# A change to a kernel

A Trainium2 kernel in raw Bass. Each change is traced through the code before it is run; then its result is given, and at the end why.

## The inputs

From the reference program:

~~~python
kernel_name = 'mk_audio_tower_d1_tok_audfeat256_r4_e70821'
~~~

The reference program's inputs, by name, type and shape:

~~~text
x: float32 [64, 250, 128]
L0_tok_kernel: float32 [3, 128, 64]
L0_tok_bias: float32 [64]
L0_tok_beta: float32 [64]
L0_tok_moving_mean: float32 [64]
L0_tok_moving_var: float32 [64]
L0_attn_w_qkv: float32 [192, 64]
L0_attn_b_qkv: float32 [192]
L0_attn_w_proj: float32 [64, 64]
L0_attn_b_proj: float32 [64]
L0_attn_scale: float32 []
L0_attn_riem_scale: float32 []
L0_attn_grassman_scale: float32 []
L0_attn_bn_gamma: float32 [24]
L0_attn_bn_beta: float32 [24]
L0_attn_bn_mean: float32 [24]
L0_attn_bn_var: float32 [24]
L0_attn_conv_w: float32 [8, 24]
L0_attn_conv_b: float32 [8]
L0_ffn_W1: float32 [64, 256]
L0_ffn_b1: float32 [256]
L0_ffn_Wg: float32 [256, 8]
L0_ffn_bg: float32 [8]
L0_ffn_Wd: float32 [8, 256, 64]
L0_ffn_bd: float32 [8, 64]
~~~

## The kernel

This version passes the check below. Parts that the changes do not touch are left out, as marked.

~~~python
from contextlib import ExitStack
import numpy as np
import concourse.bass as bass
from concourse import mybir
F32 = mybir.dt.float32
F32R = mybir.dt.float32r
BF16 = mybir.dt.bfloat16
ALU = mybir.AluOpType
ACT = mybir.ActivationFunctionType
AX = mybir.AxisListType
H, D = 8, 8
C = H * D
# ... lines 13 to 15 left out
N = TIN - TAPS + 1
NT = N // 2
XT = TIN // 2
PW = 2 * N
E = 8
HID = 256
FT = 3
# ... lines 23 to 30 left out
def audio_tower(nc, x, w65, w128, wqk, fbias, vbias, kconv, chan, wall, wbias, mixw, mixbn, cw, cbn, consts, out):
# ... lines 32 to 36 left out
    with ExitStack() as ctx:
        def sb(name, shape, dt=F32, stack=ctx):
            return stack.enter_context(nc.sbuf_tensor(name, shape, dt))
        def sem(name):
            return ctx.enter_context(nc.semaphore(name))
# ... lines 42 to 45 left out
        ps = ctx.enter_context(nc.psum_tensor("ps", [128, 8, 512], F32))
# ... lines 47 to 64 left out
        with ExitStack() as st:
# ... lines 66 to 93 left out
            urgent_loaded, small_loaded = sem("urgent_loaded"), sem("small_loaded")
            a_early, a_late = sem("a_early"), sem("a_late")
            a_sqrt, late_sqrt, a_ones = sem("a_sqrt"), sem("late_sqrt"), sem("a_ones")
            wb_moved = sem("wb_moved")
            x_in = [sem("x_in_even"), sem("x_in_odd")]
            xT_ready, xs_ready, y_ready = sem("xT_ready"), sem("xs_ready"), sem("y_ready")
            ysc_ready, hg_ready, h_kept = sem("ysc_ready"), sem("hg_ready"), sem("h_kept")
            sum_ready, mean_ready, zc_ready = sem("sum_ready"), sem("mean_ready"), sem("zc_ready")
            zsq_ready, ssq_ready, var_ready = sem("zsq_ready"), sem("ssq_ready"), sem("var_ready")
            std_ready, rstd_ready, z_ready = sem("std_ready"), sem("rstd_ready"), sem("z_ready")
            zT_ready, zh_ready, zl_ready = sem("zT_ready"), sem("zh_ready"), sem("zl_ready")
            qk_ready, qkt_ready = sem("qk_ready"), sem("qkt_ready")
            gram_ready, graw_ready = sem("gram_ready"), sem("graw_ready")
            zt_out = [sem("zt_out_even"), sem("zt_out_odd")]
            top_out = [sem("top_out_even"), sem("top_out_odd")]
            gram_out = [sem("gram_out_even"), sem("gram_out_odd")]
# ... lines 110 to 127 left out
            with nc.Block() as block:
# ... lines 129 to 216 left out
                def _(act):
# ... lines 218 to 229 left out
                    def keep_h(g, par):
                        act.wait_ge(hg_ready, g + 1)
                        nc.scalar.copy(h_all[:, bass.ds(8 * g, 8), :], hg[:, par]).then_inc(h_kept, 1)
# ... lines 233 to 235 left out
                    def squares(g, par):
# ... lines 237 to 239 left out
                        nc.scalar.activation(zsq[:, par], zc[:, par], ACT.Square).then_inc(zsq_ready, 1)
                    def split_z(g, par):
# ... lines 242 to 244 left out
                        nc.scalar.copy(zh[:, par], ps[:, ZT_BANK, 0:4 * NT]).then_inc(zh_ready, 1)
                    def keep_qk(g, par):
# ... lines 247 to 250 left out
                        for k in range(2):
                            nc.scalar.copy(qkt[:, par, 4 * k:4 * k + 4, :],
                                           ps[0:NT, QK_BANK + k, :].rearrange("p (t c) -> p t c", t=4)
                                           ).then_inc(qkt_ready, 1)
                    def keep_gram(g, par):
# ... lines 256 to 258 left out
                        nc.scalar.copy(graw[:, par], ps[:, G_BANK, :].rearrange("p (b c) -> p b c", b=4)
# ... lines 260 to 384 left out
        FEATURES, FINISH = 10, 4
# ... lines 386 to 388 left out
        T_BANK, O_BANK, SIDE = 4, 6, 7
        T_Q1, T_Q2, T_Q3, T_V, T_G1, T_G2, T_G3, T_K1, T_K2, T_K3 = range(FEATURES)
        PROLOGUE = (T_Q1, T_Q2, T_Q3, T_V, T_K1, T_K2, T_K3, T_G1, T_G2, T_G3)
# ... lines 392 to 401 left out
                k = s - FEATURES
                finish(task_base(p) + k + (0 if last else FEATURES), k, p - 1, 1 - par)
        def steps(p, s, do):
            for k in STEPS_AT[s % 4]:
                do(p, (s // 4 + 1) * TILES + k)
        def tile_of(p, k):
            n = TILES * UNITS * p + k
            shift, k = divmod(k, TILES * UNITS)
            unit, k = divmod(k, TILES)
            exists = n >= 0 and n < ALL_TILES if isinstance(n, int) else True
            return n, exists, shift, unit, k // FT, k % FT
        ON_POOL = (0, 2, 3, 5)
        def is_on_pool(k):
            return k % TILES in ON_POOL
        def lows(p, k, on_pool):
            share = len(ON_POOL) if on_pool else TILES - len(ON_POOL)
            return share * (UNITS * p + k // TILES) + sum(is_on_pool(j) == on_pool for j in range(k % TILES + 1))
        def pairs(eng, prologue, slot, epilogue):
            prologue()
            for s in range(NS):
                slot(0, 0, s, True, False)
            with eng.Fori(0, NP // 2 - 1) as i:
                for par, p in ((1, 2 * i + 1), (0, 2 * i + 2)):
                    for s in range(NS):
                        slot(p, par, s, False, False)
            for s in range(NS):
                slot(NP - 1, 1, s, False, True)
            epilogue()
        with ExitStack() as st:
            zs = sb("zs", [128, 2, PW], F32R, stack=st)
            qa = sb("qa", [128, PW], stack=st)
            ga = sb("ga", [128, PW], stack=st)
            qs = sb("qs", [128, PW], F32R, stack=st)
            mbh = sb("mbh", [128, 2, 6, C], F32R, stack=st)
            mbl = sb("mbl", [128, 2, 6, C], F32R, stack=st)
            fq = sb("fq", [128, 2, FT, PW], stack=st)
            fg = sb("fg", [128, 2, FT, PW], stack=st)
            kx = sb("kx", [128, 2, PW], stack=st)
            fkh = sb("fkh", [128, 2, FT, PW], F32R, stack=st)
            fkl = sb("fkl", [128, 2, FT, PW], F32R, stack=st)
            fx = sb("fx", [128, 4, PW], stack=st)
            Fh = sb("Fh", [128, 2, UH, FT, PW], F32R, stack=st)
            Fl = sb("Fl", [128, 2, UH, FT, PW], F32R, stack=st)
            prob = sb("prob", [NT, 2, UH, N], stack=st)
            probT = sb("probT", [NT, 2, 2, OG, N], stack=st)
            nmax = sb("nmax", [NT, 2, UH], stack=st)
            nms = sb("nms", [NT, 2, UH], stack=st)
            ebias = sb("ebias", [NT, 2, UH], stack=st)
            vx = sb("vx", [NT, 2, 4, H, VW], stack=st)
            oT = sb("oT", [128, 2, 2, PW], stack=st)
            rden = sb("rden", [NT, 2 * H], stack=st)
            otok = sb("otok", [NT, 4, C], stack=st)
            oc = sb("oc", [C + 1, PW], stack=st)
            hn = sb("hn", [NT, 4, C], stack=st)
            hc = sb("hc", [NT, 4, C], stack=st)
            stat2 = sb("stat2", [NT, 4, 4], stack=st)
            GP = 2 * G16
            def carver(space):
                taken = [0]
                def carve(*shape):
                    at, n = taken[0], int(np.prod(shape))
                    taken[0] += n
                    names = "abc"[:len(shape)]
                    return space[:, at:at + n].rearrange(f"p ({' '.join(names)}) -> p {' '.join(names)}",
                                                         **dict(zip(names, shape)))
                return carve
            carve = carver(fg[:].rearrange("p a f n -> p (a f n)"))
            gw = carve(GP, D, 2 * D)
            gl, av = carve(GP, D, D), carve(GP, D, D)
            ri = carve(GP, D, D)
            fac, piv, rs, sg, sn = [carve(GP, D) for _ in range(5)]
            ss = carve(G16, D)
            carve = carver(fx[:].rearrange("p a n -> p (a n)"))
            q8 = carve(GP, D, D)
            tmp = carve(GP, D, D)
            mc = carve(B, 12)
            carve = carver(fq[:, 1].rearrange("p f n -> p (f n)"))
            mm_, mt = carve(G16, D, D), carve(G16, D, D)
            b_in, top_in, b_step, b_sqrt = sem("b_in"), sem("top_in"), sem("b_step"), sem("b_sqrt")
            m_out, m_in, m_wrap = sem("m_out"), sem("m_in"), sem("m_wrap")
# ... lines 482 to 488 stand in the diff
            lo_ready = {True: sem("lo_on_pool"), False: sem("lo_on_dve")}
            l_ready, nmax_ready, nms_ready, ebias_ready = (
                sem("l_ready"), sem("nmax_ready"), sem("nms_ready"), sem("ebias_ready"))
            exp_done, t_ready, pt_ready = sem("exp_done"), sem("t_ready"), sem("pt_ready")
            o_ready, oT_ready, rden_ready = sem("o_ready"), sem("oT_ready"), sem("rden_ready")
            hsum_ready, mean2_ready, h2_kept = sem("hsum_ready"), sem("mean2_ready"), sem("h2_kept")
            hc_ready, hsq_ready, hssq_ready, var2_ready = (
                sem("hc_ready"), sem("hsq_ready"), sem("hssq_ready"), sem("var2_ready"))
            var2_kept = sem("var2_kept")
            with nc.Block() as block:
                @block.sync
                def _(sp):
                    def load(q, par):
                        for k in range(2):
                            dst = zs[C * k:C * k + C, par].bitcast(F32).rearrange("c (b t n) -> c b t n", b=2, t=2)
                            for t in range(2):
                                sp.dma_start(dst[:, :, t, :], zt_dram[bass.ds(q, 1), k, t].rearrange("a c b n -> (a c) b n")
                                             ).then_inc(zs_in[par], 16)
                    for k in range(2):
                        blocks = gram_dram[k].rearrange("b r c -> (b r c)").rearrange("(m s) -> m s", s=D * C + D)
                        for g in range(G16):
                            sp.dma_start(gl[:, 2 * g + k],
                                         blocks[128 * g:128 * g + 128, 0:D * C].rearrange("m (i c) -> m i c", c=C)[:, :, 0:D]
                                         ).then_inc(b_in, 16)
                    load(0, 0)
                    load(1, 1)
                    sp.wait_ge(b_step, M_DONE)
                    sp.dma_start(m_dram.rearrange("(g b) h i j -> (b h) g (i j)", b=16),
                                 mm_[:].rearrange("p g i j -> p g (i j)")).then_inc(m_out, 16)
                    sp.wait_ge(m_out, 16)
                    for half in range(2):
                        sp.dma_start(mc[half * C:(half + 1) * C, :, 0:D],
                                     m_dram.rearrange("b h i j -> (h i) b j")).then_inc(m_in, 16)
                    sp.wait_ge(side_ready, FEATURES)
                    load(2, 0)
                    sp.wait_ge(side_ready, 2 * FEATURES)
                    load(3, 1)
                    with sp.Fori(0, NP // 2 - 2) as i:
                        for par in range(2):
                            p = 2 * i + par + 1
                            sp.wait_ge(side_ready, 2 * FEATURES + (FEATURES + FINISH) * (p - 1) + FEATURES)
                            load(p + 3, par)
                @block.tensor
                def _(pe):
                    def feature(count, k, q, par):
                        if k == T_Q1:
                            pe.wait_ge(zs_in[par], 32 * q + 64 - 32 * par)
                        if k == T_G1:
                            pe.wait_ge(mb_ready, q + 1)
                            pe.wait_ge(qs_ready, q + 1)
                        pe.wait_ge(side_free, count)
                        if k in (T_Q1, T_Q2, T_Q3, T_K1, T_K2, T_K3):
                            at = V_Q + 128 * (k - T_Q1) if k <= T_Q3 else V_K + 128 * (k - T_K1)
                            pe.matmul(ps[:, SIDE, 0:PW], whi[:, at:at + 128], zs[:, par], start=True, stop=False)
                            mm = pe.matmul(ps[:, SIDE, 0:PW], wlo[:, at:at + 128], zs[:, par], start=False, stop=True)
                        elif k in (T_G1, T_G2, T_G3):
                            n = 2 * (k - T_G1)
                            for b in range(2):
                                for m in (mbh, mbl):
                                    mm = pe.matmul(ps[:, SIDE, b * N:(b + 1) * N],
                                                   m[:, b, n:n + 2, :].rearrange("p s c -> p (s c)"),
                                                   qs[:, b * N:(b + 1) * N], start=m is mbh, stop=m is mbl)
                        else:
                            for t in range(4):
                                for m in (whi, wlo):
                                    mm = pe.matmul(ps[0:NT, SIDE, t * C:(t + 1) * C], zs[:, par, t * NT:(t + 1) * NT],
                                                   m[:, V_V:V_V + C], start=m is whi, stop=m is wlo)
                        mm.then_inc(side_ready, 1)
                    def finish(count, k, q, par):
                        if k == 0:
                            pe.wait_ge(oT_ready, 2 * q + 2)
                        pe.wait_ge(side_free, count)
                        if k < 2:
                            for t in range(2):
                                for og in range(2):
                                    at = (2 * t + og) * 128
                                    mm = pe.transpose(ps[0:NT, SIDE, at:at + 128],
                                                      oT[:, par, og, k * N + t * NT:k * N + (t + 1) * NT], ident[:])
                        elif k == 2:
                            for b in range(2):
                                mm = pe.transpose(ps[:, SIDE, b * NT:(b + 1) * NT],
                                                  otok[:, 2 * b:2 * b + 2, :].rearrange("p t c -> p (t c)"), ident[0:NT, 0:NT])
                        else:
                            for t in range(4):
                                mm = pe.matmul(ps[0:NT, SIDE, t * C:(t + 1) * C], oc[:, t * NT:(t + 1) * NT],
                                               w[:, W_P:W_P + C], start=True, stop=True)
                        mm.then_inc(side_ready, 1)
                    def scores(s, par, o):
                        u, b, t = s // 4, s // 2 % 2, s % 2
                        dst = ps[0:NT, s % 4, o * N:(o + 1) * N]
                        terms = [(F_, k_, ft) for F_, k_ in ((Fh, fkh), (Fh, fkl), (Fl, fkh)) for ft in range(FT)]
                        for n, (F_, k_, ft) in enumerate(terms):
                            mm = pe.matmul(dst, F_[:, u % 2, o, ft, b * N + t * NT:b * N + (t + 1) * NT],
                                           k_[:, par, ft, b * N:(b + 1) * N], start=n == 0, stop=n == len(terms) - 1)
                        return mm
                    def turn(S, tb):
                        pe.wait_ge(exp_done, S + 1)
                        if not (isinstance(S, int) and S < 2):
                            pe.wait_ge(pt_ready, S - 1)
                        for mt in range(2):
                            for o in range(UH):
                                at = (UH * mt + o) * NT
                                mm = pe.transpose(ps[0:NT, T_BANK + tb, at:at + NT],
                                                  prob[:, tb, o, mt * NT:(mt + 1) * NT], ident[0:NT, 0:NT])
                        mm.then_inc(t_ready, 1)
                    def values(G, S, og, b, par):
                        pe.wait_ge(pt_ready, S + 1)
                        if b == 0:
                            pe.wait_ge(oT_ready, G)
                        for mt in range(2):
                            for j in range(OG):
                                mm = pe.matmul(ps[SLOT * j:SLOT * j + VW, O_BANK, b * N:(b + 1) * N],
                                               vx[:, par, 2 * b + mt, OG * og + j, :], probT[:, b, mt, j, :],
                                               start=mt == 0, stop=mt == 1)
                        if b == 1:
                            mm.then_inc(o_ready, 1)
                    def slot(p, par, s, first, last):
                        S = NS * p + s
                        u = s // 4
                        if s == 0:
                            pe.wait_ge(kl_ready, FT * p + FT)
                        if s % 4 == 0:
                            for on_pool, lo in lo_ready.items():
                                pe.wait_ge(lo, lows(p, TILES * u + FT - 1, on_pool))
                        if not (first and s < 4):
                            pe.wait_ge(exp_done, S - 3)
                        scores(s, par, 0)
                        slot_task(p, par, s, first, last, feature, finish)
                        if s % 4 == 0:
                            for on_pool, lo in lo_ready.items():
                                pe.wait_ge(lo, lows(p, TILES * u + TILES - 1, on_pool))
                        if s in (0, 2) and not first:
                            values(2 * p - 1, S - 3, 1, s // 2, 1 - par)
                        if s in (8, 10):
                            values(2 * p, S - 3, 0, (s - 8) // 2, par)
                        scores(s, par, 1).then_inc(l_ready, 1)
                        if not (first and s < 2):
                            turn(S - 2, s % 2)
                    def prologue():
                        pe.wait_ge(filled, 4)
                        for n, k in enumerate(PROLOGUE):
                            feature(n, k, 0, 0)
                    def epilogue():
                        turn(NS * NP - 2, 0)
                        values(2 * NP - 1, NS * NP - 3, 1, 0, 1)
                        turn(NS * NP - 1, 1)
                        values(2 * NP - 1, NS * NP - 1, 1, 1, 1)
                        for k in range(FINISH):
                            finish(task_base(NP - 1) + FINISH + k, k, NP - 1, 1)
                    pairs(pe, prologue, slot, epilogue)
                @block.scalar
                def _(act):
                    def scaled(p, k, par):
                        n, exists, shift, u, o, ft = tile_of(p, k)
                        if not exists:
                            return
                        if not (isinstance(n, int) and n < 4):
                            act.wait_ge(lo_ready[is_on_pool(k - 4)], lows(p, k - 4, is_on_pool(k - 4)))
                        head = UH * u + o
                        nc.scalar.activation(fx[:, k % 4], fq[:, (par + shift) % 2, ft, :], ACT.Copy,
                                             scale=mix[:, 0, ft, head:head + 1]).then_inc(part_ready, 1)
                    def feature(count, k, q, par):
                        if k not in (T_Q1, T_K1, T_G1):
# ... lines 652 to 667 stand in the diff
                            for t in range(2):
                                ins = nc.scalar.copy(oc[0:C, :].rearrange("c (b t n) -> c b t n", b=2, t=2)[:, :, t, :],
                                                     ps[t * C:(t + 1) * C, SIDE, 0:N].rearrange("c (b n) -> c b n", b=2))
                            ins.then_inc(side_free, 1)
                    def center_squares(q):
                        act.wait_ge(hc_ready, q + 1)
                        act.wait_ge(h2_kept, q + 1)
                        nc.scalar.activation(hn[:], hc[:], ACT.Square).then_inc(hsq_ready, 1)
                    def exps(S, sp_, bank):
                        act.wait_ge(ebias_ready, S + 1)
                        if not (isinstance(S, int) and S < 2):
                            act.wait_ge(t_ready, S - 1)
                        for o in range(UH):
                            ins = nc.scalar.activation(prob[:, sp_, o, :], ps[0:NT, bank, o * N:(o + 1) * N],
                                                       ACT.Exp, bias=ebias[:, sp_, o:o + 1])
                        ins.then_inc(exp_done, 1)
                    def copy_turned(S, s):
                        act.wait_ge(t_ready, S + 1)
                        u, b, t = s // 4, s // 2 % 2, s % 2
                        j = UH * (u % 2)
                        nc.scalar.copy(probT[:, b, :, j:j + UH, t * NT:(t + 1) * NT],
                                       ps[0:NT, T_BANK + s % 2, 0:2 * UH * NT].rearrange("p (m o n) -> p m o n", m=2, o=UH)
                                       ).then_inc(pt_ready, 1)
                    def copy_out(G, par, og):
                        act.wait_ge(o_ready, G + 1)
                        nc.scalar.copy(oT[:, par, og, :], ps[:, O_BANK, 0:PW]).then_inc(oT_ready, 1)
                    def slot(p, par, s, first, last):
                        S = NS * p + s
                        if s == 10 and not last:
                            act.wait_ge(side_free, task_base(p) + T_G3 + 1)
                        steps(p, s, lambda p, k: scaled(p, k + 1, par))
                        if not (first and s == 0):
                            exps(S - 1, (s - 1) % 2, (s - 1) % 4)
                        if s == 3 and not first:
                            copy_out(2 * p - 1, 1 - par, 1)
                        if s == 11:
                            copy_out(2 * p, par, 0)
                        slot_task(p, par, s, first, last, feature, finish)
                        if not first and s == FEATURES + FINISH:
                            center_squares(p - 1)
                        if not (first and s < 2):
                            copy_turned(S - 2, (s - 2) % NS)
                    def prologue():
                        for k in range(2):
                            for g in range(G16):
                                rows = top_dram[k, :, 16 * g:16 * g + 16].rearrange("i b (h j) -> (b h) i j", h=H)
                                act.dma_start(av[:, 2 * g + k], rows).then_inc(top_in, 16)
                        for n, k in enumerate(PROLOGUE):
                            if k == T_G1:
                                act.wait_ge(b_step, PIVOTS_DONE)
                                nc.scalar.activation(rs[:], piv[:], ACT.Sqrt).then_inc(b_sqrt, 1)
                            feature(n, k, 0, 0)
                        act.wait_ge(side_free, FEATURES)
                        for n in range(-1, 7):
                            scaled(0, n + 1, 0)
                    def epilogue():
                        exps(NS * NP - 1, 1, 3)
                        copy_turned(NS * NP - 2, NS - 2)
                        copy_turned(NS * NP - 1, NS - 1)
                        copy_out(2 * NP - 1, 1, 1)
                        for k in range(FINISH):
                            finish(task_base(NP - 1) + FINISH + k, k, NP - 1, 1)
                        center_squares(NP - 1)
                    pairs(act, prologue, slot, epilogue)
                @block.gpsimd
                def _(pool):
                    gp = nc.gpsimd
                    def low(p, k, par):
                        n, exists, shift, u, o, ft = tile_of(p, k)
                        if exists and is_on_pool(k):
                            pool.wait_ge(hi_ready, n + 1)
                            gp.tensor_tensor(Fl[:, u % 2, o, ft, :], fx[:, k % 4], Fh[:, u % 2, o, ft, :].bitcast(F32),
                                             ALU.subtract).then_inc(lo_ready[True], 1)
                    def expand(q, third):
                        pieces = [(dst, src, rows, n, sh) for dst, src, rows in ((mbh, mch, 128), (mbl, mcl, C))
                                  for n, sh in enumerate((0, 0, 1, 2, 3, 4))]
                        for dst, src, rows, n, sh in pieces[4 * third:4 * third + 4]:
                            ins = gp.tensor_tensor(
                                dst[0:rows, :, n, :].rearrange("p b (h j) -> p b h j", h=H),
                                src[:].bitcast(F32)[:, bass.ds(2 * q, 2), sh:sh + D].unsqueeze(2)
# ... lines 748 to 750 left out
                            ins.then_inc(mb_ready, 1)
                    def bias(S, sp_, u):
                        pool.wait_ge(nmax_ready, S + 1)
                        sh = shift_o[:, UH * u:UH * u + UH]
                        gp.tensor_tensor(nms[:, sp_], nmax[:, sp_], sh, ALU.subtract).then_inc(nms_ready, 1)
                        pool.wait_ge(nms_ready, S + 1)
                        if not (isinstance(S, int) and S < 2):
                            pool.wait_ge(exp_done, S - 1)
                        gp.tensor_tensor(ebias[:, sp_], nms[:, sp_], sh, ALU.add).then_inc(ebias_ready, 1)
                    def feature(count, k, q, par):
                        if k in (T_K2, T_K3):
                            for n, ft in ((0, 2), (1, 0)) if k == T_K2 else ((2, 1),):
                                pool.wait_ge(kh_ready, FT * q + n + 1)
                                gp.tensor_tensor(fkl[:, par, ft, :], kx[:, n % 2], fkh[:, par, ft, :].bitcast(F32),
                                                 ALU.subtract).then_inc(kl_ready, 1)
                    def slot(p, par, s, first, last):
                        S = NS * p + s
                        steps(p, s, lambda p, k: low(p, k - 1, par))
                        bias(S, s % 2, s // 4)
                        if s < 3 and not last:
                            expand(p + 1, s)
                        slot_task(p, par, s, first, last, feature, lambda *_: None)
                        if not first and s == FEATURES + FINISH - 1:
                            center(p - 1)
                        if not first and s == NS - 1:
                            keep_variance(p - 1)
                    def center(q):
                        pool.wait_ge(mean2_ready, q + 1)
                        gp.tensor_tensor(hc[:], hn[:], stat2[:, 1, :].unsqueeze(2).broadcast_to([NT, 4, C]),
                                         ALU.add).then_inc(hc_ready, 1)
                        gp.tensor_copy(h_all[:, bass.ds(4 * q, 4), :], hn[:]).then_inc(h2_kept, 1)
                        gp.tensor_copy(mean2[:, bass.ds(4 * q, 4)], stat2[:, 1, :])
                    def keep_variance(q):
                        pool.wait_ge(var2_ready, q + 1)
                        gp.tensor_copy(var2[:, bass.ds(4 * q, 4)], stat2[:, 3, :]).then_inc(var2_kept, 1)
                    def prologue():
                        for n, k in enumerate(PROLOGUE):
                            feature(n, k, 0, 0)
                        pool.wait_ge(m_wrap, 3)
                        for third in range(3):
                            expand(0, third)
                        for n in range(0, 7):
                            low(0, n - 1, 0)
                    def epilogue():
                        center(NP - 1)
                        keep_variance(NP - 1)
                    pairs(pool, prologue, slot, epilogue)
                @block.vector
                def _(dve):
                    nv = nc.vector
                    def mixed(p, k, par):
                        n, exists, shift, u, o, ft = tile_of(p, k)
                        if exists:
                            dve.wait_ge(part_ready, n + 1)
                            head = UH * u + o
                            nv.scalar_tensor_tensor(out=fx[:, k % 4], in0=fg[:, (par + shift) % 2, ft, :],
                                                    scalar=mix[:, 1, ft, head:head + 1], in1=fx[:, k % 4],
                                                    op0=ALU.mult, op1=ALU.add).then_inc(mixed_ready, 1)
                    def high(p, k, par):
                        n, exists, shift, u, o, ft = tile_of(p, k)
                        if exists:
                            dve.wait_ge(mixed_ready, n + 1)
                            nv.tensor_copy(Fh[:, u % 2, o, ft, :], fx[:, k % 4]).then_inc(hi_ready, 1)
                    def low(p, k, par):
                        n, exists, shift, u, o, ft = tile_of(p, k)
                        if exists and not is_on_pool(k):
                            dve.wait_ge(hi_ready, n + 1)
                            nv.tensor_tensor(Fl[:, u % 2, o, ft, :], fx[:, k % 4], Fh[:, u % 2, o, ft, :].bitcast(F32),
                                             ALU.subtract).then_inc(lo_ready[False], 1)
                    def step(p, k, par):
                        mixed(p, k, par)
                        low(p, k - 2, par)
                        high(p, k - 1, par)
                    def split_k(q, par, n, ft):
                        nv.tensor_copy(fkh[:, par, ft, :], kx[:, n % 2]).then_inc(kh_ready, 1)
                    def feature(count, k, q, par):
                        found = {T_Q2: (fq[:, par, 0, :], qa, 1), T_Q3: (fq[:, par, 1, :], qa, 2),
                                 T_G2: (fg[:, par, 0, :], ga, None), T_G3: (fg[:, par, 1, :], ga, None),
                                 T_K2: (kx[:, 1, :], qa, FT + 1), T_K3: (kx[:, 0, :], qa, FT + 2)}.get(k)
                        if found:
# ... lines 831 to 836 stand in the diff
                                nv.tensor_tensor(dst, ps[:, SIDE, 0:PW], src[:], ALU.mult).then_inc(side_free, 1)
                            else:
                                nv.scalar_tensor_tensor(out=dst, in0=ps[:, SIDE, 0:PW], scalar=fb[:, bias:bias + 1],
                                                        in1=src[:], op0=ALU.add, op1=ALU.mult).then_inc(side_free, 1)
                        if k == T_Q2:
                            nv.tensor_tensor(qs[C:], qa[C:], qs[C:].bitcast(F32), ALU.subtract).then_inc(qs_ready, 1)
                        if k == T_K2:
                            split_k(q, par, 0, 2)
                        if k in (T_K2, T_K3):
                            dve.wait_ge(side_free, count + 1)
                            split_k(q, par, k - T_K1, k - T_K2)
                        if k == T_V:
                            dve.wait_ge(side_ready, count + 1)
                            nv.tensor_tensor(vx[:, par, :, :, 0:D],
                                             ps[0:NT, SIDE, 0:4 * C].rearrange("p (t h d) -> p t h d", t=4, h=H),
                                             vb[:].rearrange("p (h d) -> p h d", h=H).unsqueeze(1)
                                             .broadcast_to([NT, 4, H, D]), ALU.add).then_inc(side_free, 1)
                    def finish(count, k, q, par):
                        if k < 2:
                            dve.wait_ge(side_ready, count + 1)
                            v = ps[0:NT, SIDE, :].rearrange("p (a v) -> p a v", v=SLOT)
                            nv.reciprocal(rden[:].unsqueeze(2), v[:, :, D:D + 1]).then_inc(rden_ready, 1)
                            dve.wait_ge(rden_ready, 2 * q + k + 1)
                            nv.tensor_tensor(otok[:, 2 * k:2 * k + 2, :].rearrange("p t (h d) -> p (t h) d", h=H), v[:, :, 0:D],
                                             rden[:].unsqueeze(2).broadcast_to([NT, 2 * H, D]), ALU.mult
                                             ).then_inc(side_free, 1)
                        if k == 3:
                            dve.wait_ge(side_ready, count + 1)
                            nv.tensor_tensor(hn[:], h_all[:, bass.ds(4 * q, 4), :],
                                             ps[0:NT, SIDE, 0:4 * C].rearrange("p (t c) -> p t c", c=C),
                                             ALU.add).then_inc(side_free, 1)
                            dve.wait_ge(side_free, count + 1)
                            nv.tensor_reduce(stat2[:, 0, :], hn[:], AX.X, ALU.add).then_inc(hsum_ready, 1)
                            dve.wait_ge(hsum_ready, q + 1)
                            nv.tensor_scalar(stat2[:, 1, :], stat2[:, 0, :], -1.0 / C, None, ALU.mult
                                             ).then_inc(mean2_ready, 1)
                    def variance(q):
                        dve.wait_ge(hsq_ready, q + 1)
                        nv.tensor_reduce(stat2[:, 2, :], hn[:], AX.X, ALU.add).then_inc(hssq_ready, 1)
                        dve.wait_ge(hssq_ready, q + 1)
                        nv.tensor_scalar(stat2[:, 3, :], stat2[:, 2, :], 1.0 / C, LN_EPS, ALU.mult, ALU.add
                                         ).then_inc(var2_ready, 1)
                    def row_max(S, sp_, bank):
                        dve.wait_ge(l_ready, S + 1)
                        if not (isinstance(S, int) and S < 2):
                            dve.wait_ge(nms_ready, S - 1)
                        nv.tensor_reduce(nmax[:, sp_], ps[0:NT, bank, 0:PW].rearrange("p (o n) -> p o n", o=UH),
                                         AX.X, ALU.max, negate=True).then_inc(nmax_ready, 1)
                    def slot(p, par, s, first, last):
                        S = NS * p + s
                        steps(p, s, lambda p, k: step(p, k, par))
                        slot_task(p, par, s, first, last, feature, finish)
                        if not first and s == NS - 1:
                            variance(p - 1)
                        row_max(S, s % 2, s % 4)
                    def grassmann():
                        steps = [0]
                        def link(ins):
                            steps[0] += 1
                            ins.then_inc(b_step, 1)
                            dve.wait_ge(b_step, steps[0])
                        link(nv.tensor_copy(gw[:, :, :, D:], eye8[:].rearrange("p (i j) -> p i j", i=D)
                                            .unsqueeze(1).broadcast_to([128, GP, D, D])))
                        dve.wait_ge(b_in, 16 * GP)
                        link(nv.tensor_copy(gw[:, :, :, 0:D], gl[:]))
                        for d in range(D - 1):
                            n = D - 1 - d
                            cols = slice(d + 1, d + 1 + D)
                            link(nv.reciprocal(piv[:, :, d:d + 1], gw[:, :, d, d:d + 1]))
                            link(nv.tensor_tensor(fac[:, :, 0:n], gw[:, :, d + 1:, d],
                                                  piv[:, :, d:d + 1].broadcast_to([128, GP, n]), ALU.mult))
                            link(nv.tensor_tensor(tmp[:, :, 0:n, :],
                                                  fac[:, :, 0:n].unsqueeze(3).broadcast_to([128, GP, n, D]),
                                                  gw[:, :, d:d + 1, cols].broadcast_to([128, GP, n, D]), ALU.mult))
                            link(nv.tensor_tensor(gw[:, :, d + 1:, cols], gw[:, :, d + 1:, cols], tmp[:, :, 0:n, :],
                                                  ALU.subtract))
                            if d >= 2:
                                feature(d - 2, PROLOGUE[d - 2], 0, 0)
                        link(nv.tensor_copy(piv[:], gw[:].rearrange("p g i j -> p g (i j)")[:, :, 0:128:17]))
                        assert steps[0] == PIVOTS_DONE, steps[0]
# ... lines 917 to 966 left out
                    def prologue():
# ... lines 968 to 972 left out
                        for n, k in enumerate(PROLOGUE):
                            if k in (T_G1, T_G2, T_G3):
# ... lines 975 to 984 left out
        with ExitStack() as st:
# ... lines 986 to 988 left out
            z2t = sb("z2t", [C + 1, 2, PW], stack=st)
            hid = sb("hid", [128, 2, 2, PW], stack=st)
            hidh = sb("hidh", [128, 2, 2, PW], F32R, stack=st)
            hidl = sb("hidl", [128, 2, 2, PW], F32R, stack=st)
# ... lines 993 to 1003 left out
            wl_in, d_std, d_rstd, d_ones, wl_ready = sem("wl_in"), sem("d_std"), sem("d_rstd"), sem("d_ones"), sem("wl_ready")
            zs2_ready, z2_ready, z2T_ready, z2t_ready = (
                sem("zs2_ready"), sem("z2_ready"), sem("z2T_ready"), sem("z2t_ready"))
            hid_ready, gelu_done, hidh_ready = sem("hid_ready"), sem("gelu_done"), sem("hidh_ready")
            hidl_ready = [sem("hidl_dve_ready"), sem("hidl_pool_ready")]
            y2_ready, y2_free, halved, added = sem("y2_ready"), sem("y2_free"), sem("halved"), sem("added")
            gexp_ready, gsum_ready, prob_ready, scaled_y = (
                sem("gexp_ready"), sem("gsum_ready"), sem("prob_ready"), sem("scaled_y"))
            d_pick, res_ready, stored = sem("d_pick"), sem("res_ready"), sem("stored")
# ... lines 1013 to 1032 left out
            with nc.Block() as block:
# ... lines 1034 to 1132 left out
                def _(act):
                    nc.scalar.activation(var2[:], var2[:], ACT.Sqrt).then_inc(d_std, 1)
                    def front(g, par):
                        act.wait_ge(z2T_ready, g + 1)
                        for k in range(2):
                            nc.scalar.copy(z2t[0:C, par].rearrange("c (t k n) -> c t k n", k=2, n=NT)[:, :, k, :],
# ... lines 1139 to 1144 left out
                        for c in range(2):
                            act.wait_ge(hid_ready, 2 * g + c + 1)
                            nc.scalar.activation(hid[:, par, c], ps[:, 1 + c, 0:PW], ACT.Gelu).then_inc(gelu_done, 1)
                            act.wait_ge(gelu_done, 2 * g + c + 1)
                            nc.scalar.copy(hidh[:, par, c], hid[:, par, c]).then_inc(hidh_ready, 1)
# ... lines 1150 to 1156 left out
                def _(pe):
# ... lines 1158 to 1165 left out
                    def first_layer(g, par, c):
# ... lines 1167 to 1170 left out
                        pe.matmul(ps[:, 1 + c, 0:PW], w[:, W_1 + 128 * c:W_1 + 128 * (c + 1)], z2t[:, par],
# ... lines 1172 to 1221 left out
def lay_out(a):
# ... lines 1223 to 1225 left out
    def with_bias(wm, bias):
        return np.concatenate([wm, bias[None]], 0)
# ... lines 1228 to 1251 left out
    scales = np.broadcast_to(a["L0_attn_riem_scale"], (128, 2, FT)).copy()
# ... lines 1253 to 1269 left out
~~~

## The check

Each version is built for the chip and then run in the instruction-level simulator with its race detector on. The run must end, and the outputs must be finite and agree with the reference within bounds. A version can fail by a data race, a semaphore race, a deadlock, NaN or inf, wrong values, a read of memory that it has not written, or a refusal by the build. The simulator fills memory that was never written with NaN and refuses most reads of bytes that still belong to an earlier tile.

## Change 1, to the kernel above

~~~diff
--- before.py
+++ after.py
@@ -482,7 +482,7 @@
             PIVOTS_DONE, M_DONE = 31, 113
             filled = sem("filled")
             zs_in = [sem("zs_in_even"), sem("zs_in_odd")]
-            side_ready, side_free = sem("side_ready"), sem("side_free")
+            side_ready, side_free, tile2_ready = sem("side_ready"), sem("side_free"), sem("tile2_ready")
             mb_ready, qs_ready, kh_ready, kl_ready = (
                 sem("mb_ready"), sem("qs_ready"), sem("kh_ready"), sem("kl_ready"))
             part_ready, mixed_ready, hi_ready = sem("part_ready"), sem("mixed_ready"), sem("hi_ready")
@@ -652,16 +652,18 @@
                             return
                         act.wait_ge(side_ready, count + 1)
                         if k == T_G1:
-                            nc.scalar.activation(fg[:, par, 2, :], ps[:, SIDE, 0:PW], ACT.Square)
                             nc.scalar.copy(ga[:], ps[:, SIDE, 0:PW]).then_inc(side_free, 1)
+                            act.wait_ge(side_free, count + 1)
+                            nc.scalar.activation(fg[:, par, 2, :], ga[:], ACT.Square).then_inc(tile2_ready, 1)
                         else:
                             bias = fb[:, 0:1] if k == T_Q1 else fb[:, FT:FT + 1]
                             tile2 = fq[:, par, 2, :] if k == T_Q1 else kx[:, 0, :]
-                            nc.scalar.activation(tile2[C:], ps[C:, SIDE, 0:PW], ACT.Identity, bias=bias[C:])
-                            nc.scalar.activation(tile2[0:C], ps[0:C, SIDE, 0:PW], ACT.Square, bias=bias[0:C])
+                            nc.scalar.activation(qa[:], ps[:, SIDE, 0:PW], ACT.Identity, bias=bias).then_inc(side_free, 1)
+                            act.wait_ge(side_free, count + 1)
                             if k == T_Q1:
-                                nc.scalar.activation(qs[:], ps[:, SIDE, 0:PW], ACT.Identity, bias=bias)
-                            nc.scalar.activation(qa[:], ps[:, SIDE, 0:PW], ACT.Identity, bias=bias).then_inc(side_free, 1)
+                                nc.scalar.copy(qs[:], qa[:])
+                            nc.scalar.activation(tile2[0:C], qa[0:C], ACT.Square)
+                            nc.scalar.copy(tile2[C:], qa[C:]).then_inc(tile2_ready, 1)
                     def finish(count, k, q, par):
                         if k == 2:
                             act.wait_ge(side_ready, count + 1)
@@ -831,6 +833,8 @@
                             dst, src, bias = found
                             dve.wait_ge(side_ready, count + 1)
                             dve.wait_ge(side_free, count)
+                            if k in (T_Q2, T_G2, T_K2):
+                                dve.wait_ge(tile2_ready, 3 * q + 1 + (T_Q2, T_G2, T_K2).index(k))
                             if k == T_K3:
                                 dve.wait_ge(kl_ready, FT * q + 1)
                             if bias is None:
~~~

### Trace

1. Hunks in order.
 - Semaphore line: `tile2_ready` is created beside `side_ready, side_free`.
 - ACT `feature`, G1: the copy of bank SIDE (7) into `ga` comes first and increments `side_free`. ACT then waits for that increment, and the Square goes `ga` to `fg[:, par, 2]` and increments `tile2_ready`.
 - ACT `feature`, Q1/K1: `qa` is written from bank 7 with `side_free`. After a self-wait, `qs` (Q1 only) is copied from `qa`, the Square goes to `tile2[0:C]`, and the copy goes to `tile2[C:]` with `tile2_ready`.
 - DVE `feature`: for k in (T_Q2, T_G2, T_K2) a wait on `tile2_ready` for `3 * q + 1 + index`.

2. Operands. Is each new ACT instruction legal? `nc.scalar.copy(qs[:], qa[:])` is SBUF to SBUF, F32 to F32R, and `qs` was F32R as an activation output before. `tile2[C:]` and `qa[C:]` both begin at partition 64. The Trainium skill's ScalarE page gives ACTIVATE SBUF or PSUM operands with the same function. Q1/K1 apply the bias while writing `qa`, so the Square of `qa` equals the earlier Square with bias. No new buffer is allocated, so no space sum is needed.

3. Same-engine order of `qa`. Do the second ACT instructions read `qa` before it has landed? The increment sits on the `qa` write and `act.wait_ge(side_free, count + 1)` follows it. In Q1 of the prologue count = 0 and the wait is for 1. Only the holder of bank 7 increments next, and for count 0 that holder is this ACT write. The next increment (Q2, DVE) needs `side_ready` 2, which needs PE past `side_free` 1. So value 1 can come only from the `qa` write. Closed by the chain of counts on bank 7.

4. Overwriting `qa`. Does K1 (count 4) overwrite `qa` while Q3 on DVE still reads it? ACT waits for `side_ready` 5; PE issues K1 only after `pe.wait_ge(side_free, 4)`, which includes the increments of Q2, Q3 and V. Q2's `qs[C:]` subtraction also reads `qa`, but it is issued on DVE before the Q3 instruction, and the Trainium skill calls the VectorE queue strict FIFO. Nothing in this place stops the prologue.

5. `qs` and Q2. DVE's `qs[C:]` subtraction now needs the `qs` copy, which is issued after `side_free` has risen. The new wait for Q2 with q = 0 is 3*0 + 1 + 0 = 1, met by Q1's last instruction, issued after the `qs` copy on ACT's FIFO queue. Q2 is served.

6. The threshold table for q = 0. `(T_Q2, T_G2, T_K2).index(k)` gives Q2: 1, G2: 2, K2: 3. The thresholds assume the order Q1, G1, K1 for the increments, which is the numeric order of `T_Q1, T_Q2, T_Q3, T_V, T_G1, T_G2, T_G3, T_K1, T_K2, T_K3`. Do the increments come in that order everywhere? In the steady loop k = s - something suggests numeric order, although part of `slot_task` is left out. The prologue is different: `PROLOGUE = (T_Q1, T_Q2, T_Q3, T_V, T_K1, T_K2, T_K3, T_G1, T_G2, T_G3)`.

7. The prologue by hand, as ACT issues it: `for n, k in enumerate(PROLOGUE)`.
 - n = 0, Q1: `tile2_ready` becomes 1.
 - n = 4, K1: becomes 2.
 - n = 7, G1: would become 3.
 On PE the same order: n = 5 is K2, waiting `side_free` 5 and raising `side_ready` to 6; n = 6 is K3, waiting `side_free` 6; n = 7 is G1, waiting `side_free` 7.

8. Bank 7 up to K2. `side_free` goes to 1 by Q1 (ACT), 2 by Q2 (DVE, `tile2_ready` 1 met), 3 by Q3, 4 by V, 5 by K1 (ACT). The DVE calls for these are printed in `grassmann`: `feature(d - 2, PROLOGUE[d - 2], 0, 0)` for d = 2..6, namely entries 0 to 4. PE then issues K2 and `side_ready` reaches 6.

9. DVE at K2, count 5, q = 0. `dve.wait_ge(side_ready, 6)` is met and `dve.wait_ge(side_free, 5)` is met. Then `dve.wait_ge(tile2_ready, 3)`: the value is 2. Who supplies the third increment? Only the two ACT lines increment `tile2_ready`, and after Q1 and K1 the next on ACT's queue is G1.

10. ACT at G1 waits `side_ready` 8. PE gives 7 with K3, after `side_free` 6, and 8 with G1, after `side_free` 7. `side_free` 6 comes from DVE's K2 `scalar_tensor_tensor`, which stands behind the wait for `tile2_ready` 3. The cycle is DVE K2 → ACT G1 → PE G1 → PE K3 → DVE K2.

11. Can a left-out line break the cycle? The DVE call sites for K2, K3 and the G features are partly left out (lines 917 to 966 and 975 to 984). Whatever their order, DVE must issue K2 for `side_free` to pass 5, and PE's printed order puts G1 after K2 and K3. ACT's prologue order is printed in full. A DVE order with G2 first would also stall, because G2's `side_ready` needs PE's G1. No ordering of the hidden calls frees it.

12. Remaining places. The `ga` path of G1: the Square reads `ga` after the self-wait, and DVE's G2 and G3 only read `ga`. `kx[:, 0]` is read by `split_k(q, par, 0, 2)` in K2, behind the new wait; after that read, its later write by ACT is covered by the chain of counts on bank 7. These do not run past the first pair.

13. Weighing. The accesses before K2 (`qa`, `qs`, bank 7) are ordered by steps 3 to 5, so no race precedes the stall. The wait for 3 at K2 of the prologue is reached on every schedule and cannot be met. The forecast is that the version hangs in the second block's prologue, with DVE at `tile2_ready`, ACT at `side_ready` or an earlier wait, and PE at `side_free` 6.

Verdict before the run: it deadlocks (chance of passing: 2 in 100).

### Result

The version deadlocked.

~~~text
DeadlockException: Deadlock detected!
simulate(): machine quiescent with 40 timeline(s) still parked — deadlock:
  core 0 I-1728: parked on SemWait { wait: SyncWait { sync_type: semaphore, id: 140, ant_name: Some("b_step"), wait_mode: sem_ge_imm, wait_value: Some(113), wait_reg: None }, receive_overhead_ns: 0 }
  core 0 I-1836: parked on SemWait { wait: SyncWait { sync_type: semaphore, id: 149, ant_name: Some("side_free"), wait_mode: sem_ge_imm, wait_value: Some(6), wait_reg: None }, receive_overhead_ns: 29 }
  core 0 I-4195: parked on SemWait { wait: SyncWait { sync_type: semaphore, id: 148, ant_name: Some("side_ready"), wait_mode: sem_ge_imm, wait_value: Some(8), wait_reg: None }, receive_overhead_ns: 8 }
[cut]
~~~

## Trying a fix

Steps 9 and 10 found it: `side_free` 6 is PE's K3 wait and `side_ready` 8 is ACT's G1 wait, both behind DVE's K2 wait for `tile2_ready` 3. One count cannot serve both orders; a semaphore per kind, counted by `q + 1`, needs no order.

~~~diff
--- before.py
+++ after.py
@@ -483,5 +483,6 @@
             filled = sem("filled")
             zs_in = [sem("zs_in_even"), sem("zs_in_odd")]
-            side_ready, side_free, tile2_ready = sem("side_ready"), sem("side_free"), sem("tile2_ready")
+            side_ready, side_free = sem("side_ready"), sem("side_free")
+            tile2_ready = {T_Q1: sem("tile2_q_ready"), T_G1: sem("tile2_g_ready"), T_K1: sem("tile2_k_ready")}
             mb_ready, qs_ready, kh_ready, kl_ready = (
                 sem("mb_ready"), sem("qs_ready"), sem("kh_ready"), sem("kl_ready"))
@@ -655,5 +656,5 @@
                             nc.scalar.copy(ga[:], ps[:, SIDE, 0:PW]).then_inc(side_free, 1)
                             act.wait_ge(side_free, count + 1)
-                            nc.scalar.activation(fg[:, par, 2, :], ga[:], ACT.Square).then_inc(tile2_ready, 1)
+                            nc.scalar.activation(fg[:, par, 2, :], ga[:], ACT.Square).then_inc(tile2_ready[k], 1)
                         else:
                             bias = fb[:, 0:1] if k == T_Q1 else fb[:, FT:FT + 1]
@@ -664,5 +665,5 @@
                                 nc.scalar.copy(qs[:], qa[:])
                             nc.scalar.activation(tile2[0:C], qa[0:C], ACT.Square)
-                            nc.scalar.copy(tile2[C:], qa[C:]).then_inc(tile2_ready, 1)
+                            nc.scalar.copy(tile2[C:], qa[C:]).then_inc(tile2_ready[k], 1)
                     def finish(count, k, q, par):
                         if k == 2:
@@ -835,5 +836,5 @@
                             dve.wait_ge(side_free, count)
                             if k in (T_Q2, T_G2, T_K2):
-                                dve.wait_ge(tile2_ready, 3 * q + 1 + (T_Q2, T_G2, T_K2).index(k))
+                                dve.wait_ge(tile2_ready[k - 1], q + 1)
                             if k == T_K3:
                                 dve.wait_ge(kl_ready, FT * q + 1)
~~~

Each kind is raised once per `q`, so K2 of the prologue waits for 1, which K1 supplies before G1. Q2, G2 and K2 still raise `side_free` only after the SBUF reads and the third tile are complete, which carries that order to `scaled` and to the next `qa` or `ga` write. The risks are two more semaphores against the limit, and a hazard in the left-out part of `slot_task`. Both look small. Chance of passing: 88 in 100.

The patched version passed the check.

The run confirms that one semaphore per kind removes the hang and that the checked run reports no fault in the later pairs; the patched version was not run on a chip. The patch cures the fault, keeps all of the change and adds no order beyond it, at the price of two more semaphores. That each kind rises once per `q` in the steady loop rests on the left-out part of `slot_task`, and is likely. The try's "One count cannot serve both orders" holds only for one threshold formula: with thresholds of its own in the prologue, 2 for K2 and 3 for G2, a single count would also avoid this cycle (not run).

## Why change 1 failed

The rule comes from the code: a wait for a count that stands for one task's increment, on a semaphore that several tasks share, assumes the order in which those tasks increment it. Before the change the third tile needed no count of its own. ACT wrote the third tile and `qs` ahead of the instruction that raised `side_free`, so DVE's `dve.wait_ge(side_free, count)` covered them, and `count` follows each sequence's own order.

A chip would hang too, since the debugging page of the Trainium skill lists unsatisfiable semaphore waits as a cause of hangs (not run on a chip).

The trace in hindsight. The forecast was right. Steps 6, 7, 9 and 10 decided it, and they hold.

Step 12's "its later write by ACT is covered" could not be seen in the deadlocked run; the patched version, which keeps a wait at K2, ran to the end with no race reported.

The deadlock bears out step 11: the left-out DVE call sites do not free the cycle. Step 6 inferred the steady order through the left-out part of `slot_task`; the prologue alone carried the finding. The orderings of steps 3 to 5 raised no reported race in the patched version either.

To carry over. When one semaphore counts several producers and a wait computes its threshold from an assumed order, check every sequence that issues them, the prologue's permuted order included.
